# A change to a kernel

A Trainium2 kernel in raw Bass. Each change is traced through the code before it is run; then its result is given, and at the end why.

## The inputs

From the reference program:

~~~python
kernel_name = 'mk_adj_ffn_d1_adj_r2_20ecc3'
~~~

The reference program's inputs, by name, type and shape:

~~~text
x: float32 [128, 128, 128]
adj: float32 [128, 128, 128]
L0_gnn_e_weight: float32 [128, 128]
L0_gnn_Wx: float32 [128, 128]
L0_gnn_Wh: float32 [128, 128]
L0_gnn_b: float32 [128]
L0_ffn_gate_w: float32 [128, 16]
L0_ffn_gate_b: float32 [16]
L0_ffn_w1: float32 [16, 128, 256]
L0_ffn_b1: float32 [16, 256]
L0_ffn_w2: float32 [16, 256, 128]
L0_ffn_b2: float32 [16, 128]
L0_ffn_gamma: float32 [128]
L0_ffn_beta: float32 [128]
~~~

## The kernel

This version passes the check below. Parts that the changes do not touch are left out, as marked.

~~~python
from contextlib import ExitStack
import concourse.bass as bass
from concourse import mybir
F32 = mybir.dt.float32
BF16 = mybir.dt.bfloat16
I32 = mybir.dt.int32
U32 = mybir.dt.uint32
ALU = mybir.AluOpType
ACT = mybir.ActivationFunctionType
AX_X = mybir.AxisListType.X
P = 128
QUAD = 4
NQ = P // QUAD
SLOTS = 8
UN = 4
GNN_EPS = 1e-7
LN_EPS = 1e-5
C_RSTD, C_NMR, C_W1, C_W2, C_TOKEN, C_POS1, C_POS2, C_SPARE = range(P, P + 8)
W_A = P + 8
C_Z, C_Y = P + 8, P + 8 + P
W_B = C_Y + P
NOWHERE = 1 << 20
ROOT_2 = -0.5 ** (1 / 3)
ROOT_1 = (-ROOT_2 / 2) ** (1 / 3)
ROOT_0 = -(ROOT_1 / 2) ** (1 / 3)
ROOT_BITS = -554016064.0
def build(nc, x, adj, eW, Wx, Wh, b, gate_w, gate_b, w1, b1, w2, b2, gamma, beta, out):
    NE, _, F = w1.shape
    NBLK = P + NE
    NQUAD = NBLK // QUAD
    RING = 12
    NIT = NBLK + 8
    NIN = NBLK + 4
    PAIRS = NE // 2
    REGION = P * P + 2 * P
    TAIL = PAIRS * REGION
    SHIFT = 4096
    ROWS = TAIL + NE * P
    with ExitStack() as ctx:
        def sb(name, shape, dt=F32):
            return ctx.enter_context(nc.sbuf_tensor(name, shape, dt))
        front = ExitStack()
        def fsb(name, shape, dt=F32):
            return front.enter_context(nc.sbuf_tensor(name, shape, dt))
        def sem(name):
            return ctx.enter_context(nc.semaphore(name))
        bank = [ctx.enter_context(nc.psum_tensor(f"bank{i}", [P, 512], F32)) for i in range(8)]
# ... lines 48 to 54 left out
        base = sb("base", [P, 2 * NE])
# ... lines 56 to 59 left out
        tok = sb("tok", [P, P], I32)
        cnt = sb("cnt", [P, 2 * NE])
# ... lines 62 to 86 left out
        sel = sb("sel", [P, NE, P], BF16)
# ... lines 88 to 100 left out
        xq = fsb("xq", [P, SLOTS, QUAD * P])
        aq = fsb("aq", [P, SLOTS, QUAD * P])
        xs = fsb("xs", [P, 2, QUAD * P])
        AX = fsb("AX", [P, P, P])
        HT = fsb("HT", [P, 2, QUAD * P])
        x2r = fsb("x2r", [P, UN, QUAD * P])
        st = fsb("st", [P, SLOTS, QUAD, W_A])
        dd = fsb("dd", [P, 2, QUAD])
        ex = fsb("ex", [P, 2, QUAD])
        den = fsb("den", [P, QUAD])
        hot = fsb("hot", [P, 2, (QUAD + 1) * 2 * NE], BF16)
        picked = fsb("picked", [P, QUAD * 2, NE])
        x1T = fsb("x1T", [P, 2, QUAD * P])
        bnb = fsb("bnb", [P, SLOTS, QUAD, 6])
        mv = fsb("mv", [P, SLOTS, QUAD, 2])
        nrm = fsb("nrm", [P, SLOTS, QUAD])
        sc = fsb("sc", [P, 5, 2 * QUAD])
        scq = fsb("scq", [P, SLOTS, QUAD])
        bnb2 = fsb("bnb2", [P, 2, QUAD, 6])
        ve2 = fsb("ve2", [P, 2, QUAD])
        root_y = fsb("root_y", [P, 2, QUAD])
        root_a = fsb("root_a", [P, 2, QUAD])
        root_b = fsb("root_b", [P, 2, QUAD])
        lgs = fsb("lgs", [P, 2, QUAD, NE])
        mvs = fsb("mvs", [P, 2, QUAD, 2])
        mx8 = fsb("mx8", [P, 2, QUAD, 8])
        ix8 = fsb("ix8", [P, 2, QUAD, 8], U32)
        s_ld = [sem(f"s_ld{i}") for i in range(SLOTS)]
        s_x2 = [sem(f"s_x2{i}") for i in range(UN)]
        s_w = sem("s_w")
        s_const = sem("s_const")
        s_scq = sem("s_scq")
        s_prep = sem("s_prep")
        s_prepe = sem("s_prepe")
# ... lines 135 to 145 left out
        s_v2 = sem("s_v2")
        s_pr = sem("s_pr")
        s_r2 = sem("s_r2")
        s_root = sem("s_root")
        s_keep = sem("s_keep")
        s_xt = sem("s_xt")
        s_xe = sem("s_xe")
        s_lg = sem("s_lg")
        s_l1 = sem("s_l1")
        s_l2 = sem("s_l2")
        s_mx = sem("s_mx")
        s_ix = sem("s_ix")
        s_kt = sem("s_kt")
        s_fill = sem("s_fill")
        s_fv = sem("s_fv")
        s_sct = [sem(f"s_sct{i}") for i in range(SLOTS)]
        s_dd, s_ex, s_w1, s_hot, s_nm, s_cnt, s_pos, s_sel, s_red, s_d, s_den, s_chain = (
            sem("s_" + k) for k in ("dd", "ex", "w1", "hot", "nm", "cnt", "pos", "sel", "red", "d", "den", "chain"))
        padded, starts, tables = sem("padded"), sem("starts"), sem("tables")
        padded_b, coded, s_row = sem("padded_b"), sem("coded"), sem("s_row")
        r_w, r_c, r_pool, r_b2, w2_ok = (sem(k) for k in ("r_w", "r_c", "r_pool", "r_b2", "w2_ok"))
        dram_a = nc.dram_tensor("rows_by_first", [ROWS, W_A], F32)
        dram_b = nc.dram_tensor("rows_by_second", [ROWS, W_B], F32)
        x_bt = x.rearrange("b l d -> l b d")
        a_bt = adj.rearrange("b l m -> l b m")
        block = front.enter_context(nc.Block())
        def hold(eng, semaphore, value):
            value = value if isinstance(value, int) else eng.to_reg(value)
            eng.wait_ge(s_const, 1)
            eng.wait_ge(semaphore, value)
        regs = {}
        def numbers(eng, table, most=NE - 1):
            n = regs[id(eng)] = regs.get(id(eng), 0) + 1
            four = [eng.alloc_register(f"expert{n}_{j}") for j in range(QUAD)]
            eng.reg_load(four, table)
            return [bass.RuntimeValue.of_register_unchecked(k).with_bounds(min_val=0, max_val=most) for k in four]
        def pad(eng, e0):
            for e in (e0, e0 + 4):
                for row in numbers(eng, padi[0:1, e:e + 4], ROWS - P):
                    eng.dma_start(dram_a.ap()[bass.ds(row, P), :], filler[:, 0:W_A]).then_inc(padded, 16)
        def pad_b(eng):
            for e in range(0, NE, 4):
                for row in numbers(eng, padi[0:1, NE + e:NE + e + 4], ROWS - P):
                    eng.dma_start(dram_b.ap()[bass.ds(row, P), :], filler[:, :]).then_inc(padded_b, 16)
        limit = {}
        def scatter(dst, idx, src, n):
            return nc.gpsimd.indirect_dma_start(dst, bass.IndirectOffsetOnAxis(ap=idx, axis=0), src, None,
                                                bounds_check=limit[n], oob_is_err=False)
        def beyond(q, n):
            return not (isinstance(q, int) and q < n)
        def quads(eng, body, n=UN):
            for u in range(n):
                body(u, u)
            with eng.Fori(1, NQ // n) as J:
                for u in range(n):
                    body(n * J + u, u)
        @block.sync
        def _(sp):
# ... lines 204 to 207 left out
            def batches(q, u):
                if beyond(q, SLOTS):
                    sp.wait_ge(s_m1, q - SLOTS + 1)
                sp.dma_start(xq[:, u, :].rearrange("p (b d) -> p b d", b=QUAD),
                             x_bt[:, bass.ds(QUAD * q, QUAD), :]).then_inc(s_ld[u], 16)
                sp.dma_start(aq[:, u, :].rearrange("p (b d) -> p b d", b=QUAD),
                             a_bt[:, bass.ds(QUAD * q, QUAD), :]).then_inc(s_ld[u], 16)
            def tiles(q, u):
                if beyond(q, UN):
                    sp.wait_ge(s_x1, q - UN + 1)
                sp.dma_start(x2r[:, u, :].rearrange("p (i d) -> p i d", i=QUAD),
                             x[:, bass.ds(QUAD * q, QUAD), :]).then_inc(s_x2[u], 16)
            def filled(dst, w, n):
                return sp.dma_start(dst.rearrange("(i p) w -> p i w", p=P),
                                    filler[:, 0:w].rearrange("p (o w) -> p o w", o=1).broadcast_to([P, n, w]))
# ... lines 223 to 232 left out
            filled(dram_b.ap()[TAIL:ROWS, :], W_B, NE).then_inc(s_fill, 16)
            sp.dma_start(W1b[:, :, 0:F], w1.rearrange("e h f -> h e f")).then_inc(r_w, 16)
            for c in range(2):
                sp.dma_start(W1b[:, :, F + c], b1.rearrange("e (c f) -> c f e", c=2)[c],
                             allow_slow_non_contiguous=True).then_inc(r_w, 16)
            for dst, src in ((gm_bc, gamma), (bt_bc, beta)):
                sp.dma_start(dst[:, :], src.rearrange("(o e) -> o e", o=1).broadcast_to([P, P])).then_inc(r_w, 16)
            with sp.Fori(2, NQ // UN) as J:
                for u in range(UN):
                    tiles(UN * J + u, u)
            sp.wait_ge(starts, 1)
            pad(sp, 0)
        @block.gpsimd
        def _(pool):
            g = nc.gpsimd
            g.memset(ident[:, :], 0.0).then_inc(s_pc, 1)
            g.memset(mhalf[:, :], -0.5)
            g.memset(eps_ln[:, :], LN_EPS)
            pool.wait_ge(s_pc, 1)
            g.affine_select(out=ident[:, :], in_=ident[:, :], compare_op=ALU.not_equal, fill=1.0, base=0,
                            pattern=[[-1, P]], channel_multiplier=1).then_inc(s_pc, 1)
            pool.wait_ge(s_pc, 2)
            g.tensor_scalar(center[:, :], ident[:, :], -1.0 / P, None, ALU.add).then_inc(s_const, 1)
            g.memset(filler[:, :], 0.0).then_inc(s_pc, 1)
            pool.wait_ge(s_pc, 3)
            g.iota(filler[:, C_TOKEN:C_TOKEN + 1].bitcast(I32), [[0, 1]], base=NOWHERE, channel_multiplier=1)
            g.iota(filler[:, C_POS2:C_POS2 + 1].bitcast(I32), [[0, 1]], base=NOWHERE,
                   channel_multiplier=1).then_inc(s_fv, 1)
            g.memset(st[:, :, :, C_SPARE], 0.0).then_inc(s_row, 1)
            def scale(q, u):
                if u % 2 == 0:
                    return
                n = 3 * ((q + 1) // 2)
                pool.wait_ge(s_st, q + 1)
                g.tensor_tensor(sc[:, 1, :], mv[:, u - 1:u + 1, :, 1].rearrange("p u j -> p (u j)"), eps_ln[:, :], ALU.add)
                g.tensor_scalar(sc[:, 0, :], nrm[:, u - 1:u + 1, :].rearrange("p u j -> p (u j)"), GNN_EPS, None,
                                ALU.max).then_inc(s_pc, 1)
                pool.wait_ge(s_pc, n + 1)
                g.tensor_tensor(sc[:, 2, :], sc[:, 0, :], sc[:, 1, :], ALU.mult).then_inc(s_pc, 1)
                pool.wait_ge(s_pc, n + 2)
                g.tensor_tensor(sc[:, 3, :], sc[:, 0, :], sc[:, 2, :], ALU.mult).then_inc(s_pc, 1)
                pool.wait_ge(s_pc, n + 3)
                if beyond(q, SLOTS):
                    pool.wait_ge(s_xs, q - SLOTS + 1)
                g.tensor_tensor(scq[:, u - 1:u + 1, :].rearrange("p u j -> p (u j)"), sc[:, 3, :], mhalf[:, :],
                                ALU.pow).then_inc(s_scq, 2)
            def send(q, u):
                hold(pool, s_d, q + 1)
                for j in range(QUAD):
                    scatter(dram_a.ap(), st[:, u, j, C_POS1:C_POS1 + 1].bitcast(I32), st[:, u, j, :],
                            ROWS).then_inc(s_sct[u], 16)
            quads(pool, scale, SLOTS)
            pool.wait_ge(s_row, 1)
            for n in (P * P, ROWS):
                limit[n] = pool.to_reg(n - 1)
            g.memset(ones[:, :], 1.0).then_inc(r_pool, 1)
            g.memset(tri[:, :], 1.0).then_inc(r_pool, 1)
            g.memset(posr[:, :, :, :], 0.0).then_inc(r_pool, 1)
            pool.wait_ge(r_pool, 3)
            g.affine_select(out=tri[:, :], in_=tri[:, :], compare_op=ALU.is_gt, fill=0.0, base=0,
                            pattern=[[1, P]], channel_multiplier=-1)
# ... lines 294 to 298 left out
            g.iota(ends[:, :, :, 1], [[0, 2], [-REGION, PAIRS]], base=1 - REGION, channel_multiplier=0,
                   allow_small_or_imprecise_dtypes=True).then_inc(r_pool, 1)
            g.iota(tok[:, :], [[1, P]], base=0, channel_multiplier=P).then_inc(r_pool, 1)
            pool.wait_ge(r_pool, 5)
            g.tensor_copy(base[:, :], posr[:, 1, QUAD, :]).then_inc(r_c, 1)
            def rest():
                g.iota(iota_b[:, :], [[P, 2]], base=0, channel_multiplier=1,
                       allow_small_or_imprecise_dtypes=True)
                g.memset(et_pe[:, :, :], 0)
                g.memset(et_act[:, :, :], 0)
                g.memset(sel[:, :, :], 0.0).then_inc(r_pool, 1)
                pool.wait_ge(r_pool, 6)
                for k in range(3):
                    g.affine_select(out=sel[:, :, :], in_=sel[:, :, :], compare_op=ALU.not_equal, fill=1.0,
                                    base=-NE * k, pattern=[[-1, NE], [0, P]],
                                    channel_multiplier=1).then_inc(r_pool, 1)
                    pool.wait_ge(r_pool, 7 + k)
            rest()
            def turn(q, u):
                if beyond(q, 3):
                    send(q - 3, (u - 3) % SLOTS)
# ... lines 320 to 323 left out
        def _(pe):
# ... lines 325 to 332 left out
            def agg(q, u):
                pe.wait_ge(s_xs, q + 1)
                if beyond(q, 2):
                    pe.wait_ge(s_ae, q - 1)
                for j in range(QUAD):
                    i = mm(ps_agg[u % 2][:, j * P:(j + 1) * P], xs[:, u % 2, j * P:(j + 1) * P],
                           aq[:, u, j * P:(j + 1) * P], start=True, stop=True)
                i.then_inc(s_m1, 1)
            def turn_h(q, u):
                if beyond(q, 1):
                    pe.wait_ge(s_x1, q)
                for j in range(QUAD):
                    i = nc.tensor.transpose(ps_ht[:, j * P:(j + 1) * P], HT[:, u % 2, j * P:(j + 1) * P], ident[:, :])
                i.then_inc(s_ht, 1)
            def turn_x(q, u):
                pe.wait_ge(s_x1, q + 1)
                if beyond(q, 1):
                    pe.wait_ge(s_xe, q)
                for j in range(QUAD):
                    i = nc.tensor.transpose(ps_xt[:, j * P:(j + 1) * P], st[:, u % SLOTS, j, 0:P],
                                            ident[:, :])
                i.then_inc(s_xt, 1)
            def logits(q, u):
                pe.wait_ge(s_xe, q + 1)
                if beyond(q, 1):
                    pe.wait_ge(s_l1, q)
                for j in range(QUAD):
                    i = mm(ps_lg[:, j * NE:(j + 1) * NE], x1T[:, u % 2, j * P:(j + 1) * P], gwc[:, :],
                           start=True, stop=True)
                i.then_inc(s_lg, 1)
            def count(q, u):
                pe.wait_ge(s_hot, q + 1)
                if beyond(q, 2):
                    pe.wait_ge(s_pos, q - 1)
                o, w = ps_agg[u % 2], 2 * NE
                m = hot[:, u % 2, w:]
                mm(o[:, 0:5 * w], ones[:, :], hot[:, u % 2, :], start=True, stop=False, skip_group_check=True)
                mm(o[:, 0:4 * w], tri[:, :], m, start=False, stop=False, skip_group_check=True)
                for k in range(3, 0, -1):
                    i = mm(o[:, (5 - k) * w:5 * w], ones[:, :], m[:, 0:k * w], start=False, stop=k == 1,
                           skip_group_check=True)
                i.then_inc(s_cnt, 1)
            def fresh(q, u):
                return mm(ps_rnn[u % 2][:, :], Ec[:, :], AX[:, bass.ds(QUAD * q, QUAD), :], start=True, stop=True,
                          skip_group_check=True)
            def steps(q, u):
                for k in range(QUAD):
                    if k or beyond(q, 1):
                        pe.wait_ge(s_th, QUAD * q + k)
                        h = (u if k else u - 1) % 2
                        mm(ps_rnn[u % 2][:, k * P:(k + 1) * P], Wh_sb[:, :],
                           HT[:, h, ((k - 1) % QUAD) * P:((k - 1) % QUAD + 1) * P], start=False, stop=True,
                           skip_group_check=True).then_inc(s_rn, 1)
                    if k == 0 and not (isinstance(q, int) and q == NQ - 1):
                        fresh(q + 1, u + 1)
                    if k == 1 and beyond(q, 1):
                        turn_h(q - 1, u - 1)
                    if k == 2 and beyond(q, 3):
                        count(q - 3, u - 3)
                    if k == 2 and beyond(q, 2):
                        logits(q - 2, u - 2)
                    if k == 3 and beyond(q, 1):
                        turn_x(q - 1, u - 1)
            quads(pe, agg, SLOTS)
            pe.wait_ge(s_ae, NQ)
            fresh(0, 0).then_inc(s_rn, 1)
            for u in range(SLOTS):
# ... lines 400 to 420 left out
        def _(act):
            a = nc.scalar.activation
            act.wait_ge(s_prep, 1)
            nc.scalar.copy(eWcT[:, :], bank[7][:, 0:P]).then_inc(s_prepe, 1)
            act.wait_ge(s_prep, 2)
            nc.scalar.copy(Ec[:, :], bank[7][:, P:2 * P])
            nc.scalar.copy(gwc[:, :], bank[7][:, 2 * P:2 * P + NE]).then_inc(s_prepe, 1)
            def scaled(q, u):
                act.wait_ge(s_scq, q + 1)
                act.wait_ge(s_ld[u], 32 * (q - u) // SLOTS + 32)
                if beyond(q, 2):
                    act.wait_ge(s_m1, q - 1)
                for j in range(QUAD):
                    i = a(xs[:, u % 2, j * P:(j + 1) * P], xq[:, u, j * P:(j + 1) * P], ACT.Identity,
                          scale=scq[:, u, j:j + 1])
                i.then_inc(s_xs, 1)
            def agg_out(q, u):
                act.wait_ge(s_m1, q + 1)
                nc.scalar.copy(AX[:, :, bass.ds(QUAD * q, QUAD)],
                               ps_agg[u % 2][:, :].rearrange("p (b t) -> p t b", b=QUAD)).then_inc(s_ae, 1)
            def first(q, u):
                scaled(q, u)
                if beyond(q, 1):
                    agg_out(q - 1, u - 1)
            def x1T_out(q, u):
                act.wait_ge(s_xt, q + 1)
                if beyond(q, 2):
                    act.wait_ge(s_lg, q - 1)
                nc.scalar.copy(x1T[:, u % 2, :], ps_xt[:, :]).then_inc(s_xe, 1)
            def exps(q, u):
                act.wait_ge(s_dd, q + 1)
                if beyond(q, 2):
                    act.wait_ge(s_w1, q - 1)
                a(ex[:, u % 2, :], dd[:, u % 2, :], ACT.Exp).then_inc(s_ex, 1)
            def steps(q, u):
                for k in range(QUAD):
                    if k == 0 and beyond(q, 2):
                        act.wait_ge(s_ht, q - 1)
                    act.wait_ge(s_rn, QUAD * q + k + 1)
                    a(HT[:, u % 2, k * P:(k + 1) * P], ps_rnn[u % 2][:, k * P:(k + 1) * P], ACT.Tanh,
                      bias=bcol[:, :]).then_inc(s_th, 1)
                    if k == 0 and beyond(q, 2):
                        x1T_out(q - 2, u - 2)
                    if k == 1 and beyond(q, 3):
                        exps(q - 3, u - 3)
                    if k == 2:
                        w2_mean(q)
                    if k == 3:
                        w2_centre(q)
            w2v = W2[:, :, :, :].rearrange("p e c f -> p (e c) f")
            def w2_mean(q):
                if isinstance(q, int) and q == 0:
                    act.wait_ge(r_b2, 16 * 4)
                else:
                    hold(act, w2_ok, 2 * q)
                a(w2junk[:, :], w2v[:, bass.ds(q, 1), :].rearrange("p o f -> p (o f)"), ACT.Identity, scale=-1.0 / P,
                  accum_out=w2m[:, bass.ds(q, 1)]).then_inc(w2_ok, 1)
            def w2_centre(q):
                hold(act, w2_ok, 2 * q + 1)
                w = w2v[:, bass.ds(q, 1), :].rearrange("p o f -> p (o f)")
                a(w, w, ACT.Identity, bias=w2m[:, bass.ds(q, 1)]).then_inc(w2_ok, 1)
            quads(act, first, SLOTS)
            agg_out(NQ - 1, UN - 1)
            quads(act, steps)
            exps(NQ - 3, UN - 3)
            x1T_out(NQ - 2, UN - 2)
            x1T_out(NQ - 1, UN - 1)
            exps(NQ - 2, UN - 2)
            exps(NQ - 1, UN - 1)
            act.wait_ge(starts, 1)
            pad(act, 8)
        @block.vector
        def _(dve):
            v = nc.vector
            def stats(q, u):
                dve.wait_ge(s_ld[u], 32 * (q - u) // SLOTS + 32)
                if beyond(q, SLOTS):
                    dve.wait_ge(s_scq, q - u % 2 - SLOTS + 2)
                for j in range(QUAD):
                    i = v.bn_stats(bnb[:, u, j, :], xq[:, u, j * P:(j + 1) * P])
                i.then_inc(s_bn, 1)
                dve.wait_ge(s_bn, q + 1)
                v.tensor_reduce(nrm[:, u, :], aq[:, u, :].rearrange("p (b d) -> p b d", b=QUAD), AX_X, ALU.add)
                for j in range(QUAD):
                    i = v.bn_aggr(mv[:, u, j, :], bnb[:, u, j, :])
                i.then_inc(s_st, 1)
            def tile_a(q, u):
                dve.wait_ge(s_ht, q + 1)
                dve.wait_ge(s_x2[u % UN], 16 * (q - u % UN) // UN + 16)
                if beyond(q, SLOTS):
                    dve.wait_ge(s_sct[u], 64 * (q - u) // SLOTS)
                v.tensor_tensor(st[:, u, :, 0:P], ps_ht[:, :].rearrange("p (i d) -> p i d", i=QUAD),
                                x2r[:, u % UN, :].rearrange("p (i d) -> p i d", i=QUAD), ALU.add).then_inc(s_x1, 1)
            def tile_b(q, u):
                dve.wait_ge(s_x1, q + 1)
                for j in range(QUAD):
                    i = v.bn_stats(bnb2[:, u % 2, j, :], st[:, u, j, 0:P])
                i.then_inc(s_b2, 1)
            def tile_b2(q, u):
                if beyond(q, 2):
                    hold(dve, s_nm, q - 1)
                hold(dve, s_b2, q + 1)
                for j in range(QUAD):
                    i = v.bn_aggr(mvs[:, u % 2, j, :], bnb2[:, u % 2, j, :])
                i.then_inc(s_pr, 1)
            def tile_b3(q, u):
                dve.wait_ge(s_pr, q + 1)
                if beyond(q, 2):
                    dve.wait_ge(s_r2, q - 1)
                v.tensor_scalar(ve2[:, u % 2, :], mvs[:, u % 2, :, 1], LN_EPS, None, ALU.add).then_inc(s_v2, 1)
            def root_0(q, u):
                dve.wait_ge(s_v2, q + 1)
                v.tensor_scalar(root_y[:, u % 2, :].bitcast(I32), ve2[:, u % 2, :].bitcast(I32), -0.5, ROOT_BITS,
                                ALU.mult, ALU.add).then_inc(s_root, 1)
            def square(n):
                def part(q, u):
                    h = u % 2
                    dve.wait_ge(s_root, 9 * q + 3 * n + 1)
                    v.tensor_tensor(root_a[:, h, :], root_y[:, h, :], root_y[:, h, :], ALU.mult).then_inc(s_root, 1)
                return part
            def against(n):
                def part(q, u):
                    h = u % 2
                    dve.wait_ge(s_root, 9 * q + 3 * n + 2)
                    v.tensor_tensor(root_b[:, h, :], root_a[:, h, :], ve2[:, h, :], ALU.mult).then_inc(s_root, 1)
                return part
            def better(n, scale):
                def part(q, u):
                    h = u % 2
                    dve.wait_ge(s_root, 9 * q + 3 * n + 3)
                    y = root_y[:, h, :]
                    i = v.scalar_tensor_tensor(out=st[:, u, :, C_RSTD] if n == 2 else y, in0=root_b[:, h, :],
                                               scalar=-3.0 * scale * scale, in1=y, op0=ALU.add, op1=ALU.mult)
                    i.then_inc(s_r2 if n == 2 else s_root, 1)
                return part
            sq_0, ag_0, be_0 = square(0), against(0), better(0, ROOT_0)
            sq_1, ag_1, be_1 = square(1), against(1), better(1, ROOT_1)
            sq_2, ag_2, be_2 = square(2), against(2), better(2, ROOT_2)
            def gate_1(q, u):
                h = u % 2
                dve.wait_ge(s_lg, q + 1)
                dve.wait_ge(s_r2, q + 1)
                v.tensor_tensor(lgs[:, h, :, :], ps_lg[:, 0:QUAD * NE].rearrange("p (i e) -> p i e", i=QUAD),
                                st[:, u, :, C_RSTD:C_RSTD + 1].broadcast_to([P, QUAD, NE]), ALU.mult).then_inc(s_l1, 1)
                v.scalar_tensor_tensor(out=st[:, u, :, C_NMR], in0=mvs[:, h, :, 0], scalar=-1.0,
                                       in1=st[:, u, :, C_RSTD], op0=ALU.mult, op1=ALU.mult).then_inc(s_nm, 1)
            def gate_2(q, u):
                h = u % 2
                dve.wait_ge(s_l1, q + 1)
                v.tensor_tensor(lgs[:, h, :, :], lgs[:, h, :, :],
                                gb_bc[:, :].rearrange("p (o e) -> p o e", o=1).broadcast_to([P, QUAD, NE]),
                                ALU.add).then_inc(s_l2, 1)
            def gate_3(q, u):
                h = u % 2
                if beyond(q, 2):
                    hold(dve, s_hot, q - 1)
                hold(dve, s_l2, q + 1)
                for j in range(QUAD):
                    i = v.max(mx8[:, h, j, :], lgs[:, h, j, :])
                i.then_inc(s_mx, 1)
            def gate_4(q, u):
                h = u % 2
                hold(dve, s_mx, q + 1)
                for j in range(QUAD):
                    i = v.max_index(ix8[:, h, j, :], mx8[:, h, j, :], lgs[:, h, j, :])
                i.then_inc(s_ix, 1)
                if beyond(q, 2):
                    dve.wait_ge(s_ex, q - 1)
                v.tensor_tensor(dd[:, h, :], mx8[:, h, :, 1], mx8[:, h, :, 0], ALU.subtract).then_inc(s_dd, 1)
            def gate_5(q, u):
                h = u % 2
                dve.wait_ge(s_ix, q + 1)
                if beyond(q, 2):
                    dve.wait_ge(s_cnt, q - 1)
                v.tensor_tensor(hot[:, h, 2 * NE:].rearrange("p (j r e) -> p j r e", j=QUAD, r=2),
                                ix8[:, h, :, 0:2].rearrange("p j (r o) -> p j r o", o=1)
                                .broadcast_to([P, QUAD, 2, NE]),
                                iota_e[:, :].rearrange("p (j r e) -> p j r e", j=QUAD, r=2),
                                ALU.is_equal).then_inc(s_hot, 1)
            def soft_1(q, u):
                dve.wait_ge(s_ex, q + 1)
                if beyond(q, 1):
                    dve.wait_ge(s_w1, q)
                v.tensor_scalar(den[:, :], ex[:, u % 2, :], 1.0, None, ALU.add).then_inc(s_den, 1)
            def soft_2(q, u):
                dve.wait_ge(s_den, 2 * q + 1)
                v.reciprocal(st[:, u, :, C_W1], den[:, :]).then_inc(s_den, 1)
            def soft_3(q, u):
                dve.wait_ge(s_den, 2 * q + 2)
                v.tensor_tensor(st[:, u, :, C_W2], st[:, u, :, C_W1], ex[:, u % 2, :], ALU.mult).then_inc(s_w1, 1)
            def place_1(q, u):
                h = u % 2
                dve.wait_ge(s_cnt, q + 1)
                if beyond(q, 1):
                    dve.wait_ge(s_sel, q)
                v.tensor_tensor(posr[:, h, :, :],
                                ps_agg[h][:, 0:(QUAD + 1) * 2 * NE].rearrange("p (j k) -> p j k", j=QUAD + 1),
                                posr[:, 1 - h, QUAD:QUAD + 1, :].broadcast_to([P, QUAD + 1, 2 * NE]),
                                ALU.add).then_inc(s_pos, 1)
            def place_2(q, u):
                h = u % 2
                dve.wait_ge(s_pos, q + 1)
                if beyond(q, 1):
                    dve.wait_ge(s_d, q)
                v.tensor_tensor(picked[:, :, :], posr[:, h, 0:QUAD, :].rearrange("p j (r e) -> p (j r) e", r=2),
                                hot[:, h, 2 * NE:].rearrange("p (k e) -> p k e", e=NE), ALU.mult).then_inc(s_sel, 1)
            def place_3(q, u):
                v.tensor_copy(st[:, u, :, C_TOKEN].bitcast(I32), tok[:, bass.ds(QUAD * q, QUAD)])
                dve.wait_ge(s_sel, q + 1)
                v.tensor_reduce(st[:, u, :, C_POS1:C_POS2 + 1].bitcast(I32),
                                picked[:, :, :].rearrange("p (j r) e -> p j r e", r=2), AX_X, ALU.max,
                                apply_absolute_value=True).then_inc(s_d, 1)
            n = [0]
            def link(i):
                n[0] += 1
                i.then_inc(s_chain, 1)
                dve.wait_ge(s_chain, n[0])
            quads(dve, stats, SLOTS)
            dve.wait_ge(s_w, 16 * 6)
            dve.wait_ge(r_b2, 16 * 4)
            B = 3 * NE
            link(v.memset(b2s[:, :], 0.0))
            link(v.tensor_reduce(b2m[0:B, :], b2k[0:B, :], AX_X, ALU.add))
            link(v.tensor_scalar(b2m[0:B, :], b2m[0:B, :], -1.0 / P, None, ALU.mult))
            link(v.tensor_scalar(b2k[0:B, :], b2k[0:B, :], b2m[0:B, :], None, ALU.add))
            link(v.tensor_copy(b2hi[0:B, :], b2k[0:B, :]))
            link(v.tensor_tensor(b2k[0:B, :], b2k[0:B, :], b2hi[0:B, :], ALU.subtract))
            link(v.tensor_copy(b2mid[0:B, :], b2k[0:B, :]))
            link(v.tensor_tensor(b2k[0:B, :], b2k[0:B, :], b2mid[0:B, :], ALU.subtract))
            link(v.tensor_copy(b2lo[0:B, :], b2k[0:B, :]))
            link(v.tensor_copy(b2s[0:B, :], b2lo[0:B, :]))
            link(v.tensor_copy(b2s[0:2 * NE, :], b2mid[0:2 * NE, :]))
            link(v.tensor_copy(b2s[0:NE, :], b2hi[0:NE, :]))
            dve.wait_ge(r_c, 1)
            link(v.memset(hot[:, :, 0:2 * NE], 0.0))
            def turn(q, u):
                order = ((tile_a, 1), (soft_1, 3), (tile_b, 1), (soft_2, 3), (place_1, 3), (tile_b2, 1), (place_2, 3),
                         (soft_3, 3), (tile_b3, 1), (gate_1, 2), (root_0, 1), (place_3, 3), (sq_0, 1), (gate_2, 2),
                         (ag_0, 1), (gate_3, 2), (be_0, 1), (gate_4, 2), (sq_1, 1), (gate_5, 2), (ag_1, 1), (be_1, 1),
                         (sq_2, 1), (ag_2, 1), (be_2, 1))
                for part, lag in order:
                    if beyond(q, lag) and not (isinstance(q, int) and q - lag >= NQ):
                        part(q - lag, (u - lag) % SLOTS)
            quads(dve, turn, SLOTS)
            for q in range(NQ, NQ + 3):
                turn(q, q % SLOTS)
            dve.wait_ge(s_d, NQ)
            final = posr[:, (NQ - 1) % 2, QUAD, :]
            pads = padi[:, :].rearrange("p (k o) -> p k o", o=2)
            ends = final[0:1, :].rearrange("p (k o) -> p k o", o=2)
            v.tensor_copy(pads[:, :, 0], ends[:, :, 0])
            v.tensor_scalar(pads[:, :, 1], ends[:, :, 1], -1.0, float(1 - P), ALU.mult, ALU.add).then_inc(starts, 1)
            link(v.memset(zeros[:, :], 0.0))
            link(v.memset(stride[:, :, :, :], float(SHIFT)))
# ... lines 675 to 691 left out
            v.tensor_tensor(code[:, :, :], code[:, :, :],
                            iota_b[:, :].rearrange("p (r c) -> p r c", r=1).broadcast_to([P, 2, 2]),
                            ALU.add).then_inc(coded, 1)
            dve.wait_ge(coded, 2)
            link(v.tensor_copy(vi[:, :, :], bank[7][0:1, :].rearrange("p (r i) -> p r i", r=2)[:, :, 0:NIN]))
# ... lines 697 to 699 left out
            link(v.tensor_scalar(et_pe[:, :, 2:NIN + 2], ei[:, :, :], NE - 1, None, ALU.min))
            v.tensor_scalar(sti[:, :, :], si[:, :, :], float(P), None, ALU.mult).then_inc(tables, 1)
        front.close()
        R = sb("R", [P, RING, QUAD, W_B])
# ... lines 704 to 721 left out
        def loads_of(r, G, u):
            return 64 * (G - u) // RING + 64
        with nc.Block() as block:
            def passes(eng, body):
                for r in range(2):
                    n = NQUAD // RING
                    for u in range(RING):
                        body(r, u, u + NQUAD * r, u, False)
                    with eng.Fori(1, n - 1) as J:
                        for u in range(RING):
                            body(r, RING * J + u, RING * J + u + NQUAD * r, u, False)
                    for u in range(RING):
                        q = NQUAD - RING + u
                        body(r, q, q + NQUAD * r, u, u == RING - 1)
            @block.sync
            def _(sp):
                def quad(r, q, G, u, last):
                    if not (isinstance(G, int) and G < RING):
                        sp.wait_ge(e_sc[u], 64 * (G - u) // RING)
                    rows = numbers(sp, sti[0:1, r, bass.ds(QUAD * q, QUAD)], ROWS - P)
                    for j, row in enumerate(rows):
                        if r == 0:
                            sp.dma_start(R[:, u, j, 0:W_A], dram_a.ap()[bass.ds(row, P), :]).then_inc(e_ld[u], 16)
                        else:
                            sp.dma_start(R[:, u, j, :], dram_b.ap()[bass.ds(row, P), :]).then_inc(e_ld[u], 16)
                sp.wait_ge(tables, 1)
                for u in range(SLOTS):
                    sp.wait_ge(s_sct[u], 64 * NQ // SLOTS)
                sp.wait_ge(s_fill, 32)
                sp.wait_ge(padded, 16 * NE)
# ... lines 752 to 765 left out
            @block.gpsimd
            def _(pool):
                g = nc.gpsimd
                def quad(r, q, G, u, last):
# ... lines 770 to 784 left out
            def _(pe):
                mm = nc.tensor.matmul
                pe.wait_ge(r_w, 16 * 5)
                pe.wait_ge(r_pool, 9)
                pe.wait_ge(w2_ok, 2 * NQ)
                pe.wait_ge(tables, 1)
                def turn(r, G, u):
                    if r:
                        pe.wait_ge(e_ld[u], loads_of(r, G, u))
                    else:
                        pe.wait_ge(e_z, G + 1)
                    if not (isinstance(G, int) and G < 1):
                        pe.wait_ge(e_xe, G)
                    for j in range(QUAD):
                        i = nc.tensor.transpose(ps_z[:, j * P:(j + 1) * P], R[:, u, j, C_Z:C_Y],
                                                ident[:, :])
                    i.then_inc(e_zt, 1)
                def first(G, u, h):
                    if h == 0:
                        pe.wait_ge(e_xe, G + 1)
                    pe.wait_ge(e_wc, 2 * G + h + 1)
                    for c in range(2):
                        for j in range(2 * h, 2 * h + 2):
                            i = mm(ps_h[c][h][:, (j % 2) * P:(j % 2 + 1) * P], wr[:, u % 2, j, c * P:(c + 1) * P],
                                   xT[:, u % 2, j * P:(j + 1) * P], start=True, stop=True)
                    i.then_inc(e_h, 1)
# ... lines 811 to 826 left out
                def experts(r, q):
                    return numbers(pe, et_pe[0:1, r, bass.ds(QUAD * q, QUAD)])
# ... lines 829 to 844 left out
            def _(act):
# ... lines 846 to 848 left out
                def turn_out(G, u):
                    act.wait_ge(e_zt, G + 1)
                    nc.scalar.copy(xT[:, u % 2, :], ps_z[:, :]).then_inc(e_xe, 1)
                def weights(r, q, G, u, j, e):
                    if j == 0 and not (isinstance(G, int) and G < 2):
                        act.wait_ge(e_h, 2 * G - 2)
                        if r == 0 or (isinstance(q, int) and q < 2):
                            act.wait_ge(e_r0, 2 * G - 2)
                        act.wait_ge(e_r1, 2 * G - 2)
                    i = nc.scalar.copy(wr[:, u % 2, j, :], W1b[:, bass.ds(e, 1), :].rearrange("p o f -> p (o f)"))
                    if j % 2:
                        i.then_inc(e_wc, 1)
                def relu(r, G, u, h):
                    n = 2 * G + h
                    act.wait_ge(e_h, n + 1)
                    if not (isinstance(G, int) and G < 1):
                        act.wait_ge(e_o, n - 1)
                    for c in range(2) if r else range(1, 2):
                        for k in range(2):
                            i = a(hs[:, h, c, k * P:(k + 1) * P], ps_h[c][h][:, k * P:(k + 1) * P], ACT.Relu,
                                  bias=wr[:, u % 2, 2 * h + k, F + c:F + c + 1])
                    i.then_inc(e_r1, 1)
                def root(G):
                    n = G - NQUAD
                    act.wait_ge(e_ve, n + 1)
                    if not (isinstance(n, int) and n < 1):
                        act.wait_ge(e_rs, n)
                    a(fsd[:, :], fve[:, :], ACT.Sqrt).then_inc(e_sd, 1)
                def experts(r, q):
                    return numbers(act, et_act[0:1, r, bass.ds(QUAD * q, QUAD)])
                def quad(r, q, G, u, last):
# ... lines 880 to 891 left out
                    if not last:
                        turn_out(G + 1, v)
                        weights(r, q + 1, G + 1, v, 2, e[2])
                        weights(r, q + 1, G + 1, v, 3, e[3])
                    if r == 1 and not start:
                        root(G - 1)
                    if last and r == 1:
                        root(G)
                passes(act, quad)
            @block.vector
            def _(dve):
                v = nc.vector
                dve.wait_ge(r_w, 16 * 5)
                def zed(r, G, u):
                    dve.wait_ge(e_ld[u], loads_of(r, G, u))
                    for j in range(QUAD):
                        i = v.tensor_scalar(R[:, u, j, C_Z:C_Y], R[:, u, j, 0:P],
                                            R[:, u, j, C_RSTD:C_RSTD + 1], R[:, u, j, C_NMR:C_NMR + 1],
                                            ALU.mult, ALU.add)
                    i.then_inc(e_z, 1)
                def relu(G, u, h):
                    n = 2 * G + h
                    dve.wait_ge(e_h, n + 1)
                    if not (isinstance(G, int) and G < 1):
                        dve.wait_ge(e_o, n - 1)
                    for k in range(2):
                        i = v.tensor_scalar(hs[:, h, 0, k * P:(k + 1) * P], ps_h[0][h][:, k * P:(k + 1) * P],
                                            wr[:, u % 2, 2 * h + k, F:F + 1], 0.0, ALU.add, ALU.max)
                    i.then_inc(e_r0, 1)
                def share(r, G, u, h):
                    dve.wait_ge(e_o, 2 * G + h + 1)
                    w = C_W2 if r else C_W1
                    for k in range(2):
                        j = 2 * h + k
                        y = R[:, u, j, C_Y:W_B]
                        i = v.scalar_tensor_tensor(out=y, in0=ps_o[h][:, k * P:(k + 1) * P],
                                                   scalar=R[:, u, j, w:w + 1],
                                                   in1=y if r else R[:, u, j, C_Z:C_Y], op0=ALU.mult,
                                                   op1=ALU.add)
                    i.then_inc(e_acc, 1)
                def norm_a(G, u):
# ... lines 933 to 942 left out
                    dve.wait_ge(e_ag, m + 1)
                    v.tensor_scalar(fve[:, :], fmv[:, :, 1], LN_EPS, None, ALU.add).then_inc(e_ve, 1)
                def norm_b(G, u):
                    m = G - NQUAD
                    y = R[:, u, :, C_Y:W_B]
                    v.tensor_tensor(y, y, gm_bc[:, :].rearrange("p (o d) -> p o d", o=1).broadcast_to([P, QUAD, P]),
                                    ALU.mult).then_inc(e_f1, 1)
                    dve.wait_ge(e_sd, m + 1)
                    v.reciprocal(frs[:, :], fsd[:, :]).then_inc(e_rs, 1)
                    dve.wait_ge(e_rs, m + 1)
                    dve.wait_ge(e_f1, m + 1)
# ... lines 954 to 958 left out
                def add_beta(G, u):
                    dve.wait_ge(e_z, G + 1)
                    x1 = R[:, u, :, 0:P]
                    v.tensor_tensor(x1, x1, bt_bc[:, :].rearrange("p (o d) -> p o d", o=1).broadcast_to([P, QUAD, P]),
                                    ALU.add).then_inc(e_beta, 1)
                def quad(r, q, G, u, last):
                    start = isinstance(q, int) and q == 0
# ... lines 966 to 988 left out
_INS = ['x', 'adj', 'L0_gnn_e_weight', 'L0_gnn_Wx', 'L0_gnn_Wh', 'L0_gnn_b', 'L0_ffn_gate_w', 'L0_ffn_gate_b',
        'L0_ffn_w1', 'L0_ffn_b1', 'L0_ffn_w2', 'L0_ffn_b2', 'L0_ffn_gamma', 'L0_ffn_beta']
def kernel(**inputs):
# ... lines 992 to 997 left out
    for name in _INS:
        a = _np.ascontiguousarray(inputs[name])
        arrays[f"in_{name}_dram"] = a
        args.append(nc.dram_tensor(f"in_{name}_dram", a.shape, _mybir.dt.from_np(a.dtype), kind="ExternalInput").ap())
    args.append(nc.dram_tensor("out_0_dram", inputs['x'].shape, F32, kind="ExternalOutput").ap())
# ... lines 1003 to 1006 left out
~~~

## The check

Each version is built for the chip and then run in the instruction-level simulator with its race detector on. The run must end, and the outputs must be finite and agree with the reference within bounds. A version can fail by a data race, a semaphore race, a deadlock, NaN or inf, wrong values, a read of memory that it has not written, or a refusal by the build. The simulator fills memory that was never written with NaN and refuses most reads of bytes that still belong to an earlier tile.

## Change 1, to the kernel above

~~~diff
--- before.py
+++ after.py
@@ -15,15 +15,14 @@
 UN = 4
 GNN_EPS = 1e-7
 LN_EPS = 1e-5
-C_RSTD, C_NMR, C_W1, C_W2, C_TOKEN, C_POS1, C_POS2, C_SPARE = range(P, P + 8)
+C_MEAN, C_RSTD, C_W1, C_W2, C_TOKEN, C_POS1, C_POS2, C_SPARE = range(P, P + 8)
 W_A = P + 8
 C_Z, C_Y = P + 8, P + 8 + P
 W_B = C_Y + P
 NOWHERE = 1 << 20
-ROOT_2 = -0.5 ** (1 / 3)
-ROOT_1 = (-ROOT_2 / 2) ** (1 / 3)
-ROOT_0 = -(ROOT_1 / 2) ** (1 / 3)
-ROOT_BITS = -554016064.0
+ROOT_1 = (3 / 8) ** 0.2
+ROOT_0 = (3 / 8 * ROOT_1) ** 0.2
+ROOT_BITS = 1594523507.0
 def build(nc, x, adj, eW, Wx, Wh, b, gate_w, gate_b, w1, b1, w2, b2, gamma, beta, out):
     NE, _, F = w1.shape
     NBLK = P + NE
@@ -107,7 +106,8 @@
         st = fsb("st", [P, SLOTS, QUAD, W_A])
         dd = fsb("dd", [P, 2, QUAD])
         ex = fsb("ex", [P, 2, QUAD])
-        den = fsb("den", [P, QUAD])
+        den = fsb("den", [P, 2, QUAD])
+        unit = fsb("unit", [P, 1])
         hot = fsb("hot", [P, 2, (QUAD + 1) * 2 * NE], BF16)
         picked = fsb("picked", [P, QUAD * 2, NE])
         x1T = fsb("x1T", [P, 2, QUAD * P])
@@ -122,7 +122,6 @@
         root_a = fsb("root_a", [P, 2, QUAD])
         root_b = fsb("root_b", [P, 2, QUAD])
         lgs = fsb("lgs", [P, 2, QUAD, NE])
-        mvs = fsb("mvs", [P, 2, QUAD, 2])
         mx8 = fsb("mx8", [P, 2, QUAD, 8])
         ix8 = fsb("ix8", [P, 2, QUAD, 8], U32)
         s_ld = [sem(f"s_ld{i}") for i in range(SLOTS)]
@@ -159,8 +158,8 @@
         s_fill = sem("s_fill")
         s_fv = sem("s_fv")
         s_sct = [sem(f"s_sct{i}") for i in range(SLOTS)]
-        s_dd, s_ex, s_w1, s_hot, s_nm, s_cnt, s_pos, s_sel, s_red, s_d, s_den, s_chain = (
-            sem("s_" + k) for k in ("dd", "ex", "w1", "hot", "nm", "cnt", "pos", "sel", "red", "d", "den", "chain"))
+        s_dd, s_ex, s_w1, s_hot, s_tok, s_cnt, s_pos, s_sel, s_red, s_d, s_den, s_chain = (
+            sem("s_" + k) for k in ("dd", "ex", "w1", "hot", "tok", "cnt", "pos", "sel", "red", "d", "den", "chain"))
         padded, starts, tables = sem("padded"), sem("starts"), sem("tables")
         padded_b, coded, s_row = sem("padded_b"), sem("coded"), sem("s_row")
         r_w, r_c, r_pool, r_b2, w2_ok = (sem(k) for k in ("r_w", "r_c", "r_pool", "r_b2", "w2_ok"))
@@ -248,6 +247,7 @@
             g.memset(ident[:, :], 0.0).then_inc(s_pc, 1)
             g.memset(mhalf[:, :], -0.5)
             g.memset(eps_ln[:, :], LN_EPS)
+            g.memset(unit[:, :], 1.0)
             pool.wait_ge(s_pc, 1)
             g.affine_select(out=ident[:, :], in_=ident[:, :], compare_op=ALU.not_equal, fill=1.0, base=0,
                             pattern=[[-1, P]], channel_multiplier=1).then_inc(s_pc, 1)
@@ -277,6 +277,8 @@
                 g.tensor_tensor(scq[:, u - 1:u + 1, :].rearrange("p u j -> p (u j)"), sc[:, 3, :], mhalf[:, :],
                                 ALU.pow).then_inc(s_scq, 2)
             def send(q, u):
+                hold(pool, s_tok, q + 1)
+                pool.wait_ge(s_w1, q + 1)
                 hold(pool, s_d, q + 1)
                 for j in range(QUAD):
                     scatter(dram_a.ap(), st[:, u, j, C_POS1:C_POS1 + 1].bitcast(I32), st[:, u, j, :],
@@ -452,6 +454,14 @@
                 if beyond(q, 2):
                     act.wait_ge(s_w1, q - 1)
                 a(ex[:, u % 2, :], dd[:, u % 2, :], ACT.Exp).then_inc(s_ex, 1)
+            def sums(q, u):
+                act.wait_ge(s_ex, q + 1)
+                a(den[:, u % 2, :], ex[:, u % 2, :], ACT.Identity, bias=unit[:, :]).then_inc(s_den, 1)
+            def tokens(q, u):
+                if beyond(q, SLOTS):
+                    act.wait_ge(s_sct[u % SLOTS], 64 * (q - u % SLOTS) // SLOTS)
+                nc.scalar.copy(st[:, u % SLOTS, :, C_TOKEN].bitcast(I32),
+                               tok[:, bass.ds(QUAD * q, QUAD)]).then_inc(s_tok, 1)
             def steps(q, u):
                 for k in range(QUAD):
                     if k == 0 and beyond(q, 2):
@@ -463,6 +473,9 @@
                         x1T_out(q - 2, u - 2)
                     if k == 1 and beyond(q, 3):
                         exps(q - 3, u - 3)
+                        sums(q - 3, u - 3)
+                    if k == 0:
+                        tokens(q, u)
                     if k == 2:
                         w2_mean(q)
                     if k == 3:
@@ -481,12 +494,15 @@
                 a(w, w, ACT.Identity, bias=w2m[:, bass.ds(q, 1)]).then_inc(w2_ok, 1)
             quads(act, first, SLOTS)
             agg_out(NQ - 1, UN - 1)
-            quads(act, steps)
+            quads(act, steps, SLOTS)
             exps(NQ - 3, UN - 3)
+            sums(NQ - 3, UN - 3)
             x1T_out(NQ - 2, UN - 2)
             x1T_out(NQ - 1, UN - 1)
             exps(NQ - 2, UN - 2)
+            sums(NQ - 2, UN - 2)
             exps(NQ - 1, UN - 1)
+            sums(NQ - 1, UN - 1)
             act.wait_ge(starts, 1)
             pad(act, 8)
         @block.vector
@@ -517,17 +533,15 @@
                     i = v.bn_stats(bnb2[:, u % 2, j, :], st[:, u, j, 0:P])
                 i.then_inc(s_b2, 1)
             def tile_b2(q, u):
-                if beyond(q, 2):
-                    hold(dve, s_nm, q - 1)
                 hold(dve, s_b2, q + 1)
                 for j in range(QUAD):
-                    i = v.bn_aggr(mvs[:, u % 2, j, :], bnb2[:, u % 2, j, :])
+                    i = v.bn_aggr(st[:, u, j, C_MEAN:C_RSTD + 1], bnb2[:, u % 2, j, :])
                 i.then_inc(s_pr, 1)
             def tile_b3(q, u):
                 dve.wait_ge(s_pr, q + 1)
                 if beyond(q, 2):
                     dve.wait_ge(s_r2, q - 1)
-                v.tensor_scalar(ve2[:, u % 2, :], mvs[:, u % 2, :, 1], LN_EPS, None, ALU.add).then_inc(s_v2, 1)
+                v.tensor_scalar(ve2[:, u % 2, :], st[:, u, :, C_RSTD], LN_EPS, None, ALU.add).then_inc(s_v2, 1)
             def root_0(q, u):
                 dve.wait_ge(s_v2, q + 1)
                 v.tensor_scalar(root_y[:, u % 2, :].bitcast(I32), ve2[:, u % 2, :].bitcast(I32), -0.5, ROOT_BITS,
@@ -535,35 +549,39 @@
             def square(n):
                 def part(q, u):
                     h = u % 2
-                    dve.wait_ge(s_root, 9 * q + 3 * n + 1)
+                    dve.wait_ge(s_root, 8 * q + 4 * n + 1)
                     v.tensor_tensor(root_a[:, h, :], root_y[:, h, :], root_y[:, h, :], ALU.mult).then_inc(s_root, 1)
                 return part
             def against(n):
                 def part(q, u):
                     h = u % 2
-                    dve.wait_ge(s_root, 9 * q + 3 * n + 2)
+                    dve.wait_ge(s_root, 8 * q + 4 * n + 2)
                     v.tensor_tensor(root_b[:, h, :], root_a[:, h, :], ve2[:, h, :], ALU.mult).then_inc(s_root, 1)
                 return part
-            def better(n, scale):
+            def inner(n, scale):
                 def part(q, u):
                     h = u % 2
-                    dve.wait_ge(s_root, 9 * q + 3 * n + 3)
+                    dve.wait_ge(s_root, 8 * q + 4 * n + 3)
+                    v.scalar_tensor_tensor(out=root_a[:, h, :], in0=root_b[:, h, :], scalar=-10 / 3 * scale ** 2,
+                                           in1=root_b[:, h, :], op0=ALU.add, op1=ALU.mult).then_inc(s_root, 1)
+                return part
+            def outer(n, scale):
+                def part(q, u):
+                    h = u % 2
+                    dve.wait_ge(s_root, 8 * q + 4 * n + 4)
                     y = root_y[:, h, :]
-                    i = v.scalar_tensor_tensor(out=st[:, u, :, C_RSTD] if n == 2 else y, in0=root_b[:, h, :],
-                                               scalar=-3.0 * scale * scale, in1=y, op0=ALU.add, op1=ALU.mult)
-                    i.then_inc(s_r2 if n == 2 else s_root, 1)
+                    i = v.scalar_tensor_tensor(out=st[:, u, :, C_RSTD] if n else y, in0=root_a[:, h, :],
+                                               scalar=5 * scale ** 4, in1=y, op0=ALU.add, op1=ALU.mult)
+                    i.then_inc(s_r2 if n else s_root, 1)
                 return part
-            sq_0, ag_0, be_0 = square(0), against(0), better(0, ROOT_0)
-            sq_1, ag_1, be_1 = square(1), against(1), better(1, ROOT_1)
-            sq_2, ag_2, be_2 = square(2), against(2), better(2, ROOT_2)
+            sq_0, ag_0, in_0, ou_0 = square(0), against(0), inner(0, ROOT_0), outer(0, ROOT_0)
+            sq_1, ag_1, in_1, ou_1 = square(1), against(1), inner(1, ROOT_1), outer(1, ROOT_1)
             def gate_1(q, u):
                 h = u % 2
                 dve.wait_ge(s_lg, q + 1)
                 dve.wait_ge(s_r2, q + 1)
                 v.tensor_tensor(lgs[:, h, :, :], ps_lg[:, 0:QUAD * NE].rearrange("p (i e) -> p i e", i=QUAD),
                                 st[:, u, :, C_RSTD:C_RSTD + 1].broadcast_to([P, QUAD, NE]), ALU.mult).then_inc(s_l1, 1)
-                v.scalar_tensor_tensor(out=st[:, u, :, C_NMR], in0=mvs[:, h, :, 0], scalar=-1.0,
-                                       in1=st[:, u, :, C_RSTD], op0=ALU.mult, op1=ALU.mult).then_inc(s_nm, 1)
             def gate_2(q, u):
                 h = u % 2
                 dve.wait_ge(s_l1, q + 1)
@@ -597,16 +615,11 @@
                                 .broadcast_to([P, QUAD, 2, NE]),
                                 iota_e[:, :].rearrange("p (j r e) -> p j r e", j=QUAD, r=2),
                                 ALU.is_equal).then_inc(s_hot, 1)
-            def soft_1(q, u):
-                dve.wait_ge(s_ex, q + 1)
-                if beyond(q, 1):
-                    dve.wait_ge(s_w1, q)
-                v.tensor_scalar(den[:, :], ex[:, u % 2, :], 1.0, None, ALU.add).then_inc(s_den, 1)
             def soft_2(q, u):
-                dve.wait_ge(s_den, 2 * q + 1)
-                v.reciprocal(st[:, u, :, C_W1], den[:, :]).then_inc(s_den, 1)
+                dve.wait_ge(s_den, q + 1)
+                v.reciprocal(st[:, u, :, C_W1], den[:, u % 2, :]).then_inc(s_red, 1)
             def soft_3(q, u):
-                dve.wait_ge(s_den, 2 * q + 2)
+                dve.wait_ge(s_red, q + 1)
                 v.tensor_tensor(st[:, u, :, C_W2], st[:, u, :, C_W1], ex[:, u % 2, :], ALU.mult).then_inc(s_w1, 1)
             def place_1(q, u):
                 h = u % 2
@@ -625,7 +638,6 @@
                 v.tensor_tensor(picked[:, :, :], posr[:, h, 0:QUAD, :].rearrange("p j (r e) -> p (j r) e", r=2),
                                 hot[:, h, 2 * NE:].rearrange("p (k e) -> p k e", e=NE), ALU.mult).then_inc(s_sel, 1)
             def place_3(q, u):
-                v.tensor_copy(st[:, u, :, C_TOKEN].bitcast(I32), tok[:, bass.ds(QUAD * q, QUAD)])
                 dve.wait_ge(s_sel, q + 1)
                 v.tensor_reduce(st[:, u, :, C_POS1:C_POS2 + 1].bitcast(I32),
                                 picked[:, :, :].rearrange("p (j r) e -> p j r e", r=2), AX_X, ALU.max,
@@ -654,10 +666,10 @@
             dve.wait_ge(r_c, 1)
             link(v.memset(hot[:, :, 0:2 * NE], 0.0))
             def turn(q, u):
-                order = ((tile_a, 1), (soft_1, 3), (tile_b, 1), (soft_2, 3), (place_1, 3), (tile_b2, 1), (place_2, 3),
-                         (soft_3, 3), (tile_b3, 1), (gate_1, 2), (root_0, 1), (place_3, 3), (sq_0, 1), (gate_2, 2),
-                         (ag_0, 1), (gate_3, 2), (be_0, 1), (gate_4, 2), (sq_1, 1), (gate_5, 2), (ag_1, 1), (be_1, 1),
-                         (sq_2, 1), (ag_2, 1), (be_2, 1))
+                order = ((tile_a, 1), (soft_2, 3), (tile_b, 1), (soft_3, 3), (place_1, 3), (tile_b2, 1), (place_2, 3),
+                         (tile_b3, 1), (gate_1, 2), (root_0, 1), (place_3, 3), (sq_0, 1), (gate_2, 2),
+                         (ag_0, 1), (gate_3, 2), (in_0, 1), (gate_4, 2), (ou_0, 1), (sq_1, 1), (gate_5, 2), (ag_1, 1),
+                         (in_1, 1), (ou_1, 1))
                 for part, lag in order:
                     if beyond(q, lag) and not (isinstance(q, int) and q - lag >= NQ):
                         part(q - lag, (u - lag) % SLOTS)
@@ -906,8 +918,8 @@
                     dve.wait_ge(e_ld[u], loads_of(r, G, u))
                     for j in range(QUAD):
                         i = v.tensor_scalar(R[:, u, j, C_Z:C_Y], R[:, u, j, 0:P],
-                                            R[:, u, j, C_RSTD:C_RSTD + 1], R[:, u, j, C_NMR:C_NMR + 1],
-                                            ALU.mult, ALU.add)
+                                            R[:, u, j, C_MEAN:C_MEAN + 1], R[:, u, j, C_RSTD:C_RSTD + 1],
+                                            ALU.subtract, ALU.mult)
                     i.then_inc(e_z, 1)
                 def relu(G, u, h):
                     n = 2 * G + h
~~~

### Trace

1. Inventory, in diff order.
- Constants: column 128 becomes `C_MEAN`, 129 `C_RSTD`; `C_NMR` and `ROOT_2` go; new `ROOT_1`, `ROOT_0`, `ROOT_BITS`.
- `den` gains two halves, `unit` [P,1] is new, `mvs` goes.
- `s_nm` is replaced by `s_tok`.
- Pool: memset of `unit`; `send` gains waits on `s_tok` and `s_w1`.
- ACT: new `sums` (`ex`, `unit`, `den`, `s_den`) and `tokens` (`tok`, `st`, `s_sct`, `s_tok`); `steps` unrolled by SLOTS; tail calls of `sums`.
- DVE: `tile_b2` and `tile_b3` use `st` columns; the root has two cubic-order passes; the NMR op, `soft_1` and the token copy go; `s_red` is now used; the order list is altered.
- Second block: `zed` uses mean and rstd with subtract, mult.

2. Do the new root constants give a true reciprocal root? Let y = s·z and A = z²v. Then root_b = s²A, and `inner` with `outer` gives s⁵·z·(5 − 10/3·A + A²) = (8/3)s⁵·z·(15/8 − 10/8·A + 3/8·A²). The bracket is the third-order step. For n=1, s⁵ = 3/8 gives scale 1. For n=0, s⁵ = 3/8·ROOT_1 leaves scale ROOT_1, about 0.822. ROOT_0 is about 0.79. The seed 1594523507 lies 2.94 million below the usual 1597463007, which is 0.35 of a binade, a factor of 0.784. The scales match, and the integer result near 1.06e9 stays positive.

3. Root semaphore counts: `root_0` adds 1, the n=0 parts add 4, and the n=1 square, against and inner add 3, so 8 per quad. For q=0 the waits are 1,2,3,4 then 5,6,7,8, with `outer(1)` adding to `s_r2`. For q=5 the first wait is 41, after 40 plus `root_0`. `8 * q + 4 * n + 1` agrees. `inner` overwrites root_a after `against` has read it, because its wait of 8q+4n+3 is met by that instruction's increment.

4. `bn_aggr` writes `st[:, u, j, C_MEAN:C_RSTD + 1]`, adjacent mean and variance, fp32 in SBUF. Can slot u still be in a scatter? `tile_a` waits `s_sct[u]` for 64·(q−u)/8 earlier in the same turn, and `tile_b2` waits `s_b2`, which follows `s_x1`. Variance is read by `tile_b3` after `s_pr`, then replaced by `outer(1)` at the end of the chain, whose root waits follow `s_v2`. No reader of the old `mvs` is left in the printed lines, and the `s_nm` wait guarded only that buffer.

5. `zed` computes (x1 − mean)·rstd, equal to the old x1·rstd + nmr. Pad rows hold 0 in both columns and give 0.

6. `den` and `ex`. `sums(q)` waits `s_ex >= q+1`. It overwrites the half of quad q−2; `exps(q)` just before waited `s_w1 >= q-1`, meaning `soft_3(q-2)` is done, which waited `s_red` from `soft_2(q-2)`. `soft_2` waits `s_den >= q+1`, one increment per quad from ACT alone. For q=31 the tail supplies `sums(NQ - 1)`. `exps(q+2)` overwrites ex only after `s_w1 >= q+1`, which lies behind `sums(q)`. Closed.

7. `unit` is written by Pool before `s_const` and every `s_scq` increment. ACT has waited `s_scq >= 32` before `steps`. Each Q7 core takes its instructions in order, so a later Pool completion covers the memset.

8. The SLOTS unroll: q runs 0..7 statically, then 8J+u for J=1..3, 32 quads in all. Parity u % 2 is unchanged, and u−3 = −3 gives −3 % 2 = 1, the right half for q−3 = 5. `w2_mean(q)` still sees integer 0 once.

9. Slot reuse in `tokens(q)`: at q=8 ACT waits `s_sct[0] >= 64`, the sends of quad 0. Those need `s_tok >= 1`, `s_w1 >= 1` and `s_d >= 1`. DVE does quad 0's work in turn 3, and ACT has issued `sums(0)` in `steps(3)`. At q=31 the need is quad 23, likewise well behind. No cycle appears. `send(q)` cannot add to `s_sct[u]` before `s_tok >= q+1`, so the count is exact.

10. Value of the token copy: `tok` holds l·1 + p·128, at most 16383, exact through fp32. The write is SBUF to SBUF, legal for ScalarE.

11. Who writes `tok`, and what orders the new reader? The writer is Pool: `g.iota(tok[:, :], ...).then_inc(r_pool, 1)`, placed after `quads(pool, scale, SLOTS)`. Then come `pool.wait_ge(r_pool, 5)` and the `base` copy with `.then_inc(r_c, 1)`. The old reader `place_3` was on DVE, past `dve.wait_ge(r_c, 1)`. The new reader is ACT. Its waits before `tokens(0, 0)` are `s_prep`, the `s_scq`, `s_ld`, `s_m1` and `s_ex`-free waits of `first`, `agg_out`'s `s_m1`, and in `steps(0,0)` only `act.wait_ge(s_rn, 1)`. None names `r_c` or `r_pool`. `tokens` itself waits on nothing at q=0.

12. Could `s_rn >= 1` carry the order indirectly? It comes from `fresh(0, 0).then_inc(s_rn, 1)`, after `pe.wait_ge(s_ae, NQ)`. `s_ae` = 32 depends on `s_m1`, `s_xs` and lastly `s_scq` = 32. That is the increment of `scale(31)`, which Pool issues before `ones`, `tri`, `posr`, the iotas and `tok`. So the chain reaches Pool only at a point ahead of the iota. PE lines 325 to 332 are left out, but they precede `agg`; a wait there for the `tok` increment would hold off `s_m1`, which `scaled(2)` needs, and Pool could not finish its scales. PE lines after `fresh(0, 0)` come too late to gate s_rn = 1. ACT's printed body from its first wait to `quads(act, steps, SLOTS)` has no other wait.

13. Correction to step 11: `first` has no wait on `s_ex`; its waits are `s_scq`, `s_ld` and `s_m1`. The finding is unaffected. `w2_mean(0)` at k=2 waits `r_b2`, a DMA count, after the token read and unrelated to Pool.

14. Consequence: Pool still has some ten small operations after `scale(31)`, while ACT has two quads of scaling, an aggregation, a copy, `fresh` and one tanh. The iota probably lands first in time, so values may well be right, but nothing orders the write of `tok` with ACT's read. A happens-before detector sees that pair on every schedule. If the read came first it would meet unwritten bytes instead.

15. Weighing: arithmetic, counts, slot reuse and deadlock trace clean. The moved read of `tok` lost its `r_c` guard, a certain unordered pair between Pool and ACT at `tokens(0, 0)`. A read of never-written memory is only a timing variant of it. The forecast is a data race.

Verdict before the run: it fails with a data race (chance of passing: 8 in 100).

### Result

The version failed with a data race.

~~~text
RaceCondition: Single-core race (core 0)
READ(tok) without proper synchronization with prior op WRITE(tok) which is Pool instruction #103, but this READ is only synchronized with Pool instructions through #95.
Prior Instruction I-472 :  PL Iota out=[dt.int32@tok_set:[[128, 128], [1, 128]]] pattern=[[1, 128]] base=0 channel_multiplier=128  update:S[r_pool]++1
Current Instruction I-1960 : ACT TensorCopy out=[dt.int32@st_set+132:[[4352, 128], [136, 4]]] in=[dt.int32@tok_set:[[128, 128], [1, 4]]]  update:S[s_tok]++1
~~~

## Trying a fix

Steps 11 and 12 found this fault. Pool instruction #103 is the `tok` iota that adds to `r_pool`; I-1960 is the ACT copy in `tokens`, covered only through #95. ACT must wait for `r_c`, as DVE does, before `steps`. `unit` lies earlier and needs nothing.

~~~diff
--- before.py
+++ after.py
@@ -495,4 +495,5 @@
             quads(act, first, SLOTS)
             agg_out(NQ - 1, UN - 1)
+            act.wait_ge(r_c, 1)
             quads(act, steps, SLOTS)
             exps(NQ - 3, UN - 3)
~~~

`r_c` rises once, after Pool's `r_pool >= 5` wait, so the `tok` iota is complete before any `tokens` call. Pool needs only ACT's `first` pass to finish its scales, and that pass lies ahead of the new wait, so no cycle shows in the printed lines. The counts on `s_den`, `s_red`, `s_root` and `s_sct` stay as traced. What remains is a second fault hidden behind this one, in the new root's accuracy or in left-out Pool lines. Chance of passing: 88 in 100.

The patched version passed the check.

The run confirms that `act.wait_ge(r_c, 1)` orders the iota before ACT's reads, with no deadlock or second fault; the patched version was not run on a chip. It is a cure. The wait also takes in Pool's `base` copy and stands ahead of all of `steps`, so it gives up the overlap of the first tanh with Pool's table setup, where a wait inside `tokens` at q = 0 would hold back less.

## Why change 1 failed

The rule is the Trainium skill's big-picture page: engines run in parallel unless a semaphore stands between them. Before change 1 the copy stood in `place_3` on the vector queue, behind `dve.wait_ge(r_c, 1)`.

The hazard is therefore real on a chip, where an early read would send wrong token numbers. How often it would happen was not measured; Pool's few short operations likely finish first.

The trace in hindsight. The forecast was right. Step 11 found the lost `r_c` guard, and step 12 decided the case by following `s_rn` back to `scale(31)`. Step 14 is loose. After `scale(31)` the chain to `tokens(0, 0)` holds two aggregations on PE (quads 30 and 31) and three `agg_out` copies on ACT (quads 29 to 31), not one of each, and `fresh` is PE's work; the finding does not rest on this. Step 14's "some ten small operations" is a guess across left-out lines: the message puts the iota eight Pool instructions beyond #95. Step 12 also reasoned across the left-out PE lines, and the result settles that doubt. Step 13 corrects a claim about `s_ex` that step 11 did not make. The recounts hold: 8 root increments per quad, `s_sct[7]` at 192 for quad 31, and a largest token of 16383. The patched version passed, which supports the closures on `den`, the root and slot reuse in the simulator.

To carry over. When a read of a table built once moves to another engine, find the wait that covered it on the old queue, and follow the new queue's waits back to see whether they reach past the instruction that writes the table.
